# A change to a kernel

A Trainium2 kernel in raw Bass. Each change is traced through the code before it is run; then its result is given, and at the end why.

## The inputs

From the reference program:

~~~python
kernel_name = 'mk_xattn_seq_d2_seqx_r4_b05c26'
~~~

The reference program's inputs, by name, type and shape:

~~~text
x: float32 [16, 512, 256]
ctx_1024: float32 [16, 1601, 256]
mask_BxSxS2_ik1: int32 [16, 512, 1601]
mask_1xS2_bf0: bool [1, 1601]
L0_xattn_Wq: float32 [256, 256]
L0_xattn_bq: float32 [256]
L0_xattn_Wk: float32 [256, 256]
L0_xattn_bk: float32 [256]
L0_xattn_Wv: float32 [256, 256]
L0_xattn_bv: float32 [256]
L0_xattn_Wo: float32 [256, 256]
L0_xattn_bo: float32 [256]
L0_xattn_ln_g: float32 [256]
L0_xattn_ln_b: float32 [256]
L1_xattn_m_norm_w: float32 [256]
L1_xattn_in_proj_w: float32 [256, 1288]
L1_xattn_conv_w: float32 [768, 4]
L1_xattn_conv_b: float32 [768]
L1_xattn_dt_bias: float32 [8]
L1_xattn_A_log: float32 [8]
L1_xattn_D_skip: float32 [8]
L1_xattn_gnorm_w: float32 [512]
L1_xattn_out_proj_w: float32 [512, 256]
L1_xattn_ca_ln_w: float32 [256]
L1_xattn_ca_ln_b: float32 [256]
L1_xattn_Wq: float32 [256, 256]
L1_xattn_Wk: float32 [256, 256]
L1_xattn_Wv: float32 [256, 256]
L1_xattn_Wo: float32 [256, 256]
~~~

## The kernel

This version passes the check below. Parts that the changes do not touch are left out, as marked.

~~~python
from contextlib import ExitStack
import concourse.bass as bass
from concourse import mybir
F32 = mybir.dt.float32
BF16 = mybir.dt.bfloat16
F32R = mybir.dt.float32r
I32 = mybir.dt.int32
U8 = mybir.dt.uint8
ALU = mybir.AluOpType
ACT = mybir.ActivationFunctionType
AX = mybir.AxisListType
P = 128
H0, HD0 = 16, 16
H1, HD1 = 8, 32
GH = 4
G0, G1 = H0 // GH, H1 // GH
NG = G0 + G1
HM, PD, NS = 8, 64, 128
DI = HM * PD
TAPS = 4
MASKED = -(2.0 ** 100)
PADDED = -(2.0 ** 120)
EPS = 1e-5
NPART = 3
TERMS = ((0, 0), (0, 1), (1, 0), (1, 1), (0, 2), (2, 0))
KROWS = len(TERMS) * HD0
SROWS = KROWS + NPART
# ... lines 28 to 32 left out
ATANH = [1.0 / n for n in (17, 15, 13, 11, 9, 7, 5, 3)]
def xattn_mamba(nc, x, xt, ctxt, mask, maskt, mask1, wq0, bq0, wk0, bk0, wv0, bv0, wo0, bo0, ln_g, ln_b,
                norm_w, w_in, conv_w, conv_b, dt_bias, a_log, d_skip, gnorm_w, w_out, ca_w, ca_b,
                wq1, wk1, wv1, wo1, out):
    B, T, D = x.shape
    S = ctxt.shape[2]
    QT = T // P
    DT = D // P
    KT = -(-S // P)
    SP = KT * P
    LAST = S - (KT - 1) * P
    SE = S + S % 2
    NCHUNK = -(-SE // 512)
    CW = -(-SE // (2 * NCHUNK)) * 2
    CHUNKS = [(c, min(CW, SE - c)) for c in range(0, SE, CW)]
    KCH = [(c, min(CW, S - c)) for c in range(0, S, CW)]
    NC = len(CHUNKS)
    VW = HD0 + 1
    VROW = H0 * VW + 32 - VW
    PAIRED = [min(c, SE - CW) for c in range(0, SE, CW)]
    RAW = GH * QT * NC
    NENT = G0 * (RAW + 1) + NC + 1
    NCOUNT = G0 * (RAW + 1)
    UNITS = GH * QT * NC // 2
    NENT1 = G1 * UNITS + 1
    NPJ0 = DT + NC + NC + KT
    NPJ = 2 * NPJ0
    NPIECE = QT * NC + KT + 1
    NCH = 2 * DI // P // 2 + 2
    XT = DI // P
    DCONST = 16
    LEAD = 1
    NLOAD = 23
    NRELOAD = 3
    NCONST = 16
    NROWS = GH + 1 + 3 * G1 + G0 - 1
    SPN = 7 + len(ATANH) + 2
    CORDER = [XT, XT + 1] + list(range(XT))
    with ExitStack() as ctx:
        def sb(name, shape, dt):
            return ctx.enter_context(nc.sbuf_tensor(name, shape, dt))
        def sem(name):
            return ctx.enter_context(nc.semaphore(name))
# ... lines 76 to 96 left out
        ident = sb("ident", [P, P], F32)
        identb = sb("identb", [P, P], BF16)
        upto = sb("upto", [P, P], F32)
        after = sb("after", [P, P], F32)
# ... lines 101 to 126 left out
        def at(name, shape, dt):
            n = 1
            for s in shape[1:]:
                n *= s
            off = place[0]
            place[0] += -(-n * (2 if dt is BF16 else 4) // 32) * 32
            return nc.alloc_sbuf_tensor_at(name, shape, dt, offset=off)
# ... lines 134 to 151 left out
        def at_offset(name, shape, dt, off):
            return nc.alloc_sbuf_tensor_at(name, shape, dt, offset=off)
        def by_head(ap):
            return ap.rearrange("p (h n) -> p h n", h=GH)
        KS = [at_offset("KS0", [P, GH, SP], BF16, k_first)]
        QS = [at_offset("QS0", [P, GH, T], BF16, q_first)]
# ... lines 158 to 162 left out
        PR = at("PR", [P, 2, GH, T], F32)
# ... lines 164 to 181 left out
        GM = at("GM", [P, P], F32)
# ... lines 183 to 198 left out
        krows = nc.dram_tensor("const_krows", (3, GH * SP), BF16, kind="Internal").ap()
        krows1 = nc.dram_tensor("const_krows1", (3, GH * SP), F32, kind="Internal").ap()
        ps = ctx.enter_context(nc.psum_tensor("ps", [P, 8, 512], F32))
# ... lines 202 to 211 left out
        s_proj = sem("s_proj")
# ... lines 213 to 218 left out
        s_vfree = sem("s_vfree")
# ... lines 220 to 233 left out
        s_raw = sem("s_raw")
        s_rawfree = sem("s_rawfree")
        s_mx = sem("s_mx")
        s_nm = sem("s_nm")
# ... lines 238 to 279 left out
        s_cum = sem("s_cum")
        s_Ecb = sem("s_Ecb")
        s_G = sem("s_G")
        s_GM = sem("s_GM")
# ... lines 284 to 312 left out
        def alone(eng):
            eng.nop(nofuse=True)
        PJ = []
        for layer in range(2):
# ... lines 317 to 322 left out
            else:
                SECOND, LASTQ = k[0] + v[:KT - 3] + k[1] + v[KT - 3:], q
# ... lines 325 to 329 left out
        def rests(b, item):
            if item[0] == 0:
                return b * NREST + rest_index[item] - len(K1)
            return b * NREST + rest_index[item] + NREST0
        BACK_AT = (8, 13, 18, 23)
# ... lines 335 to 343 left out
        ENTRIES = []
# ... lines 345 to 356 left out
        for kind, _, _ in ENTRIES:
            counted.append(counted[-1] + (kind in ("raw", "turn")))
        assert counted[-1] == NCOUNT
        SLOTS = 6
        FIRST1 = ENTRIES.index(("raw", 1, 0))
        CUTS = [(0, 61, 0, KT - 1)], [(61, FIRST1, 2, 4), (FIRST1, FIRST1 + 48, 5, KT - 1)], \
# ... lines 363 to 376 left out
        BACK_STEPS = {t: [ENTRIES[e][2] for slot in range(SLOTS) for e in beside[1].get((t, slot), ())
# ... lines 378 to 381 left out
        NSETS = 3
        assert len(ENTRIES1) == NENT1
        def raw1_place(k):
            h, i, c = k // (QT * NC // 2), k // (NC // 2) % QT, k % (NC // 2)
            return h, i, c, (PAIRED[2 * c], PAIRED[2 * c + 1])
        OUT_BANK = [0, 1, 3, 2]
        STACK = [2 * len(TERMS) * 16 + (16 if gi == 0 else 0) for gi in range(G0)]
        STACK1 = len(TERMS1) * 16
        NMX = 4
        PIECES = [(0, i, c, n) for i in range(QT) for c, n in KCH]
        PIECES += [(1, i, 0, T) for i in range(KT - 1)] + [(1, KT - 1, 0, T // 2), (1, KT - 1, T // 2, T // 2)]
        assert len(PIECES) == NPIECE and NPIECE % 2 == 0
        HALF = NPIECE // 2
        PIECE1, PIECE2, PIECE3 = 2, 10, 14
        def piece_dram(b, piece):
            kind, i, c, n = piece
            if kind == 0:
                return mask[b, i * P:(i + 1) * P, c:c + n], P, n
            rows = P if i < KT - 1 else LAST
            return maskt[b, i * P:i * P + rows, c:c + n], rows, n
        FRONT_EVERY = 7
        V_LN = (KT - 4) * 3 // 4 + 1
        V_IN = KT - 4 - V_LN
        block = ctx.enter_context(nc.Block())
        @block.sync
        def _(sp):
# ... lines 408 to 442 left out
            def load_pieces(b, bnext, lo, hi, first):
                for n in range(lo, hi):
                    src, rows, w = piece_dram(bnext, PIECES[n])
                    if not first or n >= 2:
                        sp.wait_ge(s_conv, n - 1 if first else (b + 1) * NPIECE + n - 1)
                        alone(sp)
                    sp.dma_start(stage[0:rows, n % 2, 0:w], src).then_inc(s_stage[n % 2], 16)
            def load_ctx(bnext):
                sp.dma_start(ctxs[:, :, :], ctxt[bnext].rearrange("(k p) n -> p k n", p=P)).then_inc(s_ctx, 16)
            def load_xt(bnext):
                sp.dma_start(xt_s, xt[bnext].rearrange("(k p) n -> p k n", p=P)).then_inc(s_xt, 16)
# ... lines 454 to 466 left out
            def maxima_row(b, gi):
                sp.wait_ge(s_mrow, b * G0 + gi + 1)
                alone(sp)
                sp.dma_start(QS[gi][KROWS:SROWS, :, :], mrow[gi % 2][:, :]).then_inc(s_mload[gi], 16)
            def stack_k1(b, g):
                sp.wait_ge(s_restfree, rests(b, K1[NC * (g + 1) - 1]) + 1)
                alone(sp)
                for n, (kpart, qpart) in enumerate(TERMS1):
                    sp.dma_start(f(KS1[g][HD1 * n:HD1 * (n + 1), :, 0:S]), f(khl1[:, kpart, 0:S])).then_inc(s_k1[g], 16)
            def stack_q1(b, g):
                sp.wait_ge(s_q1, b * DT + g + 1)
                alone(sp)
                for n, (kpart, qpart) in enumerate(TERMS1):
                    sp.dma_start(f(QS1[g][HD1 * n:HD1 * (n + 1), :, :]), f(q1hl[:, g, qpart, :])).then_inc(s_qs1[g], 16)
            def maxima_row1(b, g):
                sp.wait_ge(s_mrow1, b * G1 + g + 1)
                alone(sp)
                for e in range(NPART1):
                    sp.dma_start(f(QS1[g][MROW1 + 1 + e:MROW1 + 2 + e, :, :]), f(mrow1[g][16 * e:16 * e + 16, :]))\
                        .then_inc(s_mload1[g], 16)
            for first in (*s_stack, *s_mload, *s_k1, *s_qs1, *s_mload1, s_out):
                sp.nop(nofuse=True).then_inc(first, LEAD)
            load_ctx(0)
            load_xt(0)
# ... lines 491 to 506 left out
            for gi in range(2):
                stack(0, gi)
            load_pieces(None, 0, 0, NPIECE, True)
            maxima_row(0, 0)
            sp.wait_ge(s_restfree, NREST0)
# ... lines 512 to 565 left out
        def _(pool):
# ... lines 567 to 589 left out
            def convert(n, count):
                kind, i, c, w = PIECES[n]
                rows = P if kind == 0 or i < KT - 1 else LAST
                dst = maskq[:, i, c:c + w] if kind == 0 else maskk[0:rows, i, c:c + w]
                pool.wait_ge(s_stage[n % 2], count)
                alone(pool)
                nc.gpsimd.tensor_scalar(dst, stage[0:rows, n % 2, 0:w], 0.0, MASKED, ALU.is_equal, ALU.mult)\
                    .then_inc(s_conv, 1)
            def pad_masks():
                nc.gpsimd.memset(maskq[:, :, S:SE], PADDED)
                nc.gpsimd.memset(maskk[:, KT - 1, :], PADDED).then_inc(s_vfix, 1)
# ... lines 601 to 622 left out
            def zero_pads(i):
                nc.gpsimd.memset(KS[i][0:KROWS, :, S:SP], 0.0).then_inc(s_slot, 1)
# ... lines 625 to 636 left out
            with pool.Fori(0, B) as b:
# ... lines 638 to 672 left out
                def spread_a(c):
                    if c > 0:
                        pool.wait_ge(s_D, b * QT + c)
                        if c > 1:
                            pool.wait_ge(s_cum, b * (QT - 1) + c - 1)
                    nc.gpsimd.tensor_tensor(
                        aU[:, :, :], aa[:, c, :].unsqueeze(2).broadcast_to([P, HM, P]),
                        upto[:, :].unsqueeze(1).broadcast_to([P, HM, P]), ALU.mult).then_inc(s_au, 1)
                spread_a(0)
                for c in range(QT):
                    if c > 0:
                        pool.wait_ge(s_Ecb, b * (QT - 1) + c)
                        nc.gpsimd.tensor_tensor(
                            Ce[:, :, :], Ce[:, :, :],
# ... lines 687 to 726 left out
                def piece(n):
                    convert(n, (b + 1) * 16 * HALF + 16 * (n // 2 + 1))
# ... lines 729 to 747 left out
        def _(pe):
# ... lines 749 to 751 left out
            def project(b, item, bank, before):
                layer, kind, i = item
                if before is None:
                    pass
                elif before == (0, "v", before[2]):
                    pe.wait_ge(s_projfree, b * KT + before[2] + 1)
                elif before == (1, "v", before[2]):
                    pe.wait_ge(s_vfree, b * KT + before[2] + 1)
                else:
                    pe.wait_ge(s_rest, rests(b, before) + 1)
                for k in range(DT):
                    if kind == "q":
                        o = ps[:, bank, 0:T]
                        l = (wq0_s, wq1_s)[layer][:, k, i * P:(i + 1) * P]
                        r = (xt_s, xn)[layer][:, k, :]
                    elif kind == "k":
                        c, w = KCH[i[1]]
                        o = ps[:, bank, 0:w]
                        l = (wk0_s, wk1_s)[layer][:, k, i[0] * P:(i[0] + 1) * P]
                        r = ctxs[:, k, c:c + w]
                    else:
                        rows = P if i < KT - 1 else LAST
                        o = ps[0:rows, bank, 0:D]
                        l = ctxs[:, k, i * P:i * P + rows]
                        r = (wv0_s, wv1_s)[layer][:, k, :]
                    mm = pe.matmul(o, l, r, start=(k == 0), stop=(k == DT - 1))
                mm.then_inc(s_proj, 1)
            def left(b, e):
                while e >= 0 and ENTRIES[e][0] == "turn1" and isinstance(b, int):
                    e -= 1
                if e < 0:
                    pe.wait_ge(s_rawfree, LEAD + b * NCOUNT)
                elif ENTRIES[e][0] == "back":
                    pe.wait_ge(s_rest, rests(b, BACK[ENTRIES[e][2]]) + 1)
                elif ENTRIES[e][0] == "turn1":
                    pe.wait_ge(s_mrow1, b * G1)
                else:
                    pe.wait_ge(s_rawfree, LEAD + b * NCOUNT + counted[e] + 1)
            def entry(b, e):
                kind, gi, k = ENTRIES[e]
                bank = 4 + e % 2
                if kind == "raw" and k == 0:
                    pe.wait_ge(s_stack[gi], LEAD + (b + 1) * STACK[gi])
                    pe.wait_ge(s_slot, b * G0 + gi + 1)
                left(b, e - 2)
                if kind == "back":
                    project(b, BACK[k], bank, None)
                    return
                if kind == "turn1":
                    pe.wait_ge(s_nm1, b * G1)
                    pe.transpose(ps[0:NPART1 * 16, bank, 0:P], f(nm1[:, :]), ident[:, :]).then_inc(s_t1, 1)
                    return
                if kind == "turn":
                    pe.wait_ge(s_nm, b * G0 + gi + 1)
                    pe.matmul(ps[0:NPART * 16, bank, 0:P], nm0[:, :], identb[:, :], start=True, stop=True)\
                        .then_inc(s_raw, 1)
                    return
                h, i, c = k // (QT * NC), k // NC % QT, k % NC
                c0, w = CHUNKS[c]
                pe.matmul(ps[:, bank, 0:w], QS[gi][0:KROWS, h, i * P:(i + 1) * P], KS[gi][0:KROWS, h, c0:c0 + w],
                          start=True, stop=True).then_inc(s_raw, 1)
            def entry1(b, n):
                kind, g, k = ENTRIES1[n]
                bank = 2 * (n % NSETS)
                if kind == "raw" and k == 0:
                    pe.wait_ge(s_k1[g], LEAD + (b + 1) * STACK1)
                    pe.wait_ge(s_k1pad, 2 * G1 * (b + 1))
                    pe.wait_ge(s_qs1[g], LEAD + (b + 1) * STACK1)
                if n >= NSETS:
                    pe.wait_ge(s_r1free, LEAD + b * NENT1 + n - NSETS + 1)
                if kind == "turn":
                    pe.wait_ge(s_nm1, b * G1 + g + 1)
                    pe.transpose(ps[0:NPART1 * 16, bank, 0:P], f(nm1[:, :]), ident[:, :]).then_inc(s_r1, 1)
                    return
                h, i, _, cc = raw1_place(k)
                for e in range(2):
                    mm = pe.matmul(ps[:, bank + e, 0:CW], QS1[g][0:MROW1 + 1, h, i * P:(i + 1) * P],
                                   KS1[g][0:MROW1 + 1, h, cc[e]:cc[e] + CW], start=True, stop=True)
                mm.then_inc(s_r1, 1)
            def scores(b, gi, t, between):
                for half in range(2):
                    n = (gi * KT + t) * 2 + half
                    if n >= 2:
                        pe.wait_ge(s_p, b * 2 * NG * KT + n - 1)
                    for e in range(2):
                        h = 2 * half + e
                        o = ps[:, 2 * half + e, :]
                        if gi < G0:
                            pe.matmul(o, KS[gi][0:SROWS, h, t * P:(t + 1) * P], QS[gi][0:SROWS, h, :],
                                      start=True, stop=False)
                            mm = pe.matmul(o, identb[:, :], maskk[:, t, :], start=False, stop=True)
                        else:
                            mm = pe.matmul(o, KS1[gi - G0][0:SROWS1, h, t * P:(t + 1) * P], QS1[gi - G0][0:SROWS1, h, :],
                                           start=True, stop=True)
                        if e == 1:
                            mm.then_inc(s_s, 1)
                        between(t, h)
            def times_v(b, gi, t, between):
                if t == 0:
                    if gi == G0:
                        pe.wait_ge(s_vfree, (b + 1) * KT)
                    else:
                        pe.wait_ge(s_ctxn, LEAD + b * NG + gi)
                    if gi > G0:
                        pe.wait_ge(s_scopy, b * G1 + gi - G0)
                if gi == 0:
                    pe.wait_ge(s_projfree, b * KT + t + 1)
                pe.wait_ge(s_p, b * 2 * NG * KT + (gi * KT + t + 1) * 2)
                for j in range(GH):
                    if gi < G0:
                        h = gi * GH + j
                        l = v0[:, t, h * VW:h * VW + 32]
                    else:
                        h = (gi - G0) * GH + j
                        l = v1[:, t, h * HD1:(h + 1) * HD1]
                    mm = pe.matmul(ps[32 * j:32 * j + 32, 6, :], l, PR[:, t % 2, j, :],
                                   start=(t == 0), stop=(t == KT - 1), tile_position=(0, 32 * j))
                if gi >= G0:
                    between(t + 1, 4)
                    for j in range(GH):
                        mm = pe.matmul(ps[32 * j:32 * j + 32, 7, :], ones[:, 0:32], PR[:, t % 2, j, :],
                                       start=(t == 0), stop=(t == KT - 1), tile_position=(0, 32 * j))
                mm.then_inc(s_pv, 1)
                if gi < G0:
                    between(t + 1, 4)
                between(t + 1, 5)
            def sums(b, gi):
                if gi < G0:
                    pe.wait_ge(s_ctxn, LEAD + b * NG + gi + 1)
                    pe.wait_ge(s_projfree, (b + 1) * KT)
                    if gi > 0:
                        pe.wait_ge(s_norm, LEAD + b * NG + gi)
                    src, pk = ctxn[:, gi, :], pick0
                else:
                    pe.wait_ge(s_scopy, b * G1 + gi - G0 + 1)
                    src, pk = rs[:, :], pick1
                for i in range(QT):
                    mm = pe.matmul(ps[32 * i:32 * i + 32, 7, 0:P], pk[:, :], src[:, i * P:(i + 1) * P], start=True, stop=True,
                                   tile_position=(0, 32 * i))
                mm.then_inc(s_sum, 1)
            def spread(b, gi, i):
                n = b * (G0 + 1) * QT + min(gi, G0) * QT
                if i == 0:
                    pe.wait_ge(s_rs, b * NG + gi + 1)
                else:
                    pe.wait_ge(s_spread, n + i)
                r = slice(32 * i, 32 * i + 32)
                pe.matmul(ps[:, 7, i * P:(i + 1) * P], sel[r, :], rsm[r, :], start=True, stop=True,
                          tile_position=(32 * i, 0)).then_inc(s_spread, 1)
            def group(b, gi):
                pos = gi - G0 if gi >= G0 else gi + G1
                be = b + 1 if gi >= G0 else b
                def between(t, slot):
                    if t == 1 and 0 < gi < G0 and slot < QT:
                        spread(b, gi - 1, slot)
                    for e in beside[pos].get((t, slot), ()):
                        entry(be, e)
                if gi < G0:
                    pe.wait_ge(s_mload[gi], LEAD + (b + 1) * 16)
                    pe.wait_ge(s_stack[gi], LEAD + (b + 1) * STACK[gi])
                    pe.wait_ge(s_slot, b * G0 + gi + 1)
                else:
                    pe.wait_ge(s_mload1[gi - G0], LEAD + (b + 1) * 16 * NPART1)
                for t in range(KT + 1):
                    if t < KT:
                        scores(b, gi, t, between)
                    if t == 0 and 0 < gi < G0:
                        sums(b, gi - 1)
                    if gi == 0 and t < KT:
                        project(b, V0[t], 7, V0[t - 1] if t else None)
                    if t >= 1:
                        times_v(b, gi, t - 1, between)
                    else:
                        between(0, 4)
                        between(0, 5)
            def window_sums(b, c):
                pe.wait_ge(s_au, b * QT + c + 1)
                pe.wait_ge(s_dec, b + 1)
                if c > 1:
                    pe.wait_ge(s_Ecb, b * (QT - 1) + c - 1)
                elif c == 1:
                    pe.wait_ge(s_Ld, b * QT + 1)
                for e in range(2):
                    mm = pe.matmul(ps[:, 4 + e, :], after[:, :], aU[:, 4 * e:4 * e + 4, :], start=True, stop=True)
                mm.then_inc(s_D, 1)
            def whole_decays(b):
                pe.wait_ge(s_a, b + 1)
                pe.wait_ge(s_rawfree, LEAD + (b + 1) * NCOUNT)
                av = aa[:, :, :].rearrange("p c h -> p (c h)")
                pe.matmul(ps[:, 4, 0:QT * HM], after[:, :], av, start=True, stop=True)
                pe.matmul(ps[:, 4, QT * HM:2 * QT * HM], ones[:, :], av, start=True, stop=True).then_inc(s_dps, 1)
            for first in (s_pv, s_yp):
                pe.nop(nofuse=True).then_inc(first, LEAD)
            pe.wait_ge(s_xt, 16)
            pe.wait_ge(s_ctx, 16)
            for n, item in enumerate(FRONT):
                project(0, item, pj_bank[item], FRONT[n - 2] if n >= 2 else None)
            for e in ALONE0:
                entry(0, e)
            with pe.Fori(0, B) as b:
                pe.wait_ge(s_fin, LEAD + b * QT)
                pe.wait_ge(s_conv, (b + 1) * NPIECE)
                pe.wait_ge(s_vfix, 2 + 2 * b)
                for g in range(G0):
                    group(b, g)
                sums(b, G0 - 1)
                pe.wait_ge(s_wl, 16 * NRELOAD * (b + 1))
                second = list(SECOND)
                def fill(n):
                    for _ in range(n):
                        k = len(SECOND) - len(second)
                        item = second.pop(0)
                        project(b, item, pj_bank[item], SECOND[k - 2] if k >= 2 else None)
                def project_out(wo, lo, hi, n, gi=None):
                    for i in range(QT):
                        if gi is not None:
                            spread(b, gi, i)
                        for g in range(lo, hi):
                            mm = pe.matmul(ps[:, i, 0:D], ctxn[:, g, i * P:(i + 1) * P], wo[:, g, :],
                                           start=(g == 0), stop=(g == n - 1))
                        if hi == n:
                            mm.then_inc(s_o, 1)
                pe.wait_ge(s_p, (b * NG + G0) * KT * 2)
                project_out(wo0_s, 0, G0 - 1, G0, G0 - 1)
                fill(1)
                pe.wait_ge(s_norm, LEAD + b * NG + G0)
                project_out(wo0_s, G0 - 1, G0, G0)
                fill(1)
                fill(NC - 2 + V_LN)
                pe.wait_ge(s_y, QT * (b + 1))
                for i in range(QT):
                    pe.wait_ge(s_xs, b * QT + i + 1)
                    for k in range(DT):
                        mm = pe.transpose(ps[:, k, i * P:(i + 1) * P], xs[:, i, k * P:(k + 1) * P], ident[:, :])
                mm.then_inc(s_xst, 1)
                fill(1)
                pe.wait_ge(s_xn, DT * (b + 1))
                for j in range(1 + NCH + XT):
                    bank = (2 + j) % 4
                    if j == NCH + 1:
                        whole_decays(b)
                    elif j == NCH + 2:
                        window_sums(b, 0)
                    if j == 4:
                        pe.wait_ge(s_sp, b * SPN + 1)
                    elif j >= 5:
                        pe.wait_ge(s_rawcp, b * NCH + j - 4)
                    if j == 0:
                        for i in range(QT):
                            for k in range(DT):
                                mm = pe.matmul(ps[:, bank, i * HM:(i + 1) * HM], xn[:, k, i * P:(i + 1) * P],
                                               win_s[:, k, 2 * DI + 2 * NS:2 * DI + 2 * NS + HM],
                                               start=(k == 0), stop=(k == DT - 1))
                    else:
                        c0 = DI + CORDER[j - 1] * P if j <= NCH else (j - 1 - NCH) * P
                        for k in range(DT):
                            mm = pe.matmul(ps[:, bank, :], win_s[:, k, c0:c0 + P], xn[:, k, :],
                                           start=(k == 0), stop=(k == DT - 1))
                    mm.then_inc(s_in, 1)
                fill(V_IN)
                for c in range(QT):
                    cs = slice(c * P, (c + 1) * P)
                    nb = b * QT + c
                    if c > 0:
                        window_sums(b, c)
                    if c == 0:
                        pe.wait_ge(s_xc, NCH * (b + 1))
                        pe.wait_ge(s_zs, XT * (b + 1))
                    if c > 0:
                        pe.wait_ge(s_dx, nb)
                        pe.wait_ge(s_btok, b * (QT - 1) + min(c, QT - 1))
                    if c > 0:
                        pe.wait_ge(s_GM, nb)
                    pe.matmul(ps[:, 1, 0:P], xc[:, NCH - 2, cs], xc[:, NCH - 1, cs], start=True, stop=True)\
                        .then_inc(s_G, 1)
                    for i in range(XT):
                        mm = pe.transpose(ps[:, 0, i * P:(i + 1) * P], xc[:, i, cs], ident[:, :])
                    mm.then_inc(s_tok, 1)
                    if c < QT - 1:
                        pe.wait_ge(s_h, LEAD + b * (QT - 1) + c)
                        pe.transpose(ps[:, 3, 0:P], xc[:, NCH - 2, cs], ident[:, :]).then_inc(s_bt, 1)
                    if c > 0:
                        pe.wait_ge(s_Ld, nb + 1)
                        for e in range(2):
                            mm = pe.matmul(ps[:, 4 + e, :], ones[:, :], aU[:, 4 * e:4 * e + 4, :],
                                           start=True, stop=True)
                        mm.then_inc(s_cum, 1)
                    fill(1)
                    pe.wait_ge(s_M, nb + 1)
                    pe.wait_ge(s_dx, nb + 1)
                    if c > 0:
                        pe.wait_ge(s_yt, nb * XT)
                        pe.wait_ge(s_CE, b * (QT - 1) + c)
                        pe.wait_ge(s_h, LEAD + b * (QT - 1) + c)
                    for h in range(HM):
                        i, e = h // 2, h % 2
                        o = ps[64 * e:64 * e + 64, 2, i * P:(i + 1) * P]
                        mm = pe.matmul(o, dx[:, h * PD:(h + 1) * PD], Ld[:, h, :], start=True, stop=(c == 0),
                                       tile_position=(0, 64 * e))
                        if c > 0:
                            mm = pe.matmul(o, Hst[:, h * PD:(h + 1) * PD], Ce[:, h, :], start=False, stop=True,
                                           tile_position=(0, 64 * e))
                    mm.then_inc(s_yp, 1)
                    if c < QT - 1:
                        pe.wait_ge(s_dx2, b * (QT - 1) + c + 1)
                        pe.wait_ge(s_btok, b * (QT - 1) + c + 1)
                        if c > 0:
                            pe.wait_ge(s_h, LEAD + b * (QT - 1) + c)
                        pe.matmul(ps[:, 3, :], btok[:, :], dx2[:, :], start=True, stop=True).then_inc(s_hp, 1)
                def project_block(i):
                    for k in range(XT):
                        mm = pe.matmul(ps[:, OUT_BANK[i], 0:D], yt[:, k, i * P:(i + 1) * P], wout_s[:, k, :],
                                       start=(k == 0), stop=(k == XT - 1))
                    mm.then_inc(s_op, 1)
                pe.wait_ge(s_g, b * QT + QT - 1)
                pe.wait_ge(s_h, LEAD + (b + 1) * (QT - 1))
                for i in range(QT - 1):
                    project_block(i)
                pe.wait_ge(s_g2, QT * (b + 1))
                for i in range(QT):
                    for k in range(XT):
                        mm = pe.matmul(ps[:, 4, i:i + 1], zs[:, k, i * P:(i + 1) * P], ones[:, 0:1],
                                       start=(k == 0), stop=(k == XT - 1))
                mm.then_inc(s_op, 1)
                project_block(QT - 1)
                fill(3)
                assert not second
                pe.wait_ge(s_blk, QT * (b + 1))
                for i in range(QT):
                    pe.wait_ge(s_xs1, b * QT + i + 1)
                    for k in range(DT):
                        mm = pe.transpose(ps[:, 2 + k, i * P:(i + 1) * P], xs1[:, i, k * P:(k + 1) * P], ident[:, :])
                mm.then_inc(s_xst1, 1)
                pe.wait_ge(s_xn1, DT * (b + 1))
                for item in LASTQ:
                    project(b, item, pj_bank[item], None)
                front = list(FRONT)
                def forward():
                    n = len(FRONT) - len(front)
                    item = front.pop(0)
                    if n == 0:
                        pe.wait_ge(s_xt, 16 * (b + 2))
                        pe.wait_ge(s_ctx, 16 * (b + 2))
                        pe.wait_ge(s_vfree, (b + 1) * KT)
                    project(b + 1, item, pj_bank[item], FRONT[n - 2] if n >= 2 else None)
                pe.wait_ge(s_q1, (b + 1) * DT)
                for n in range(NENT1):
                    entry1(b, n)
                    if n % FRONT_EVERY == FRONT_EVERY - 1 and front:
                        forward()
                assert not front
                pe.wait_ge(s_rest, rests(b + 1, FRONT[-1]) + 1)
                pe.wait_ge(s_r1free, LEAD + (b + 1) * NENT1)
                for g in range(G1):
                    group(b, G0 + g)
                pe.wait_ge(s_norm, LEAD + b * NG + NG - 1)
                pe.wait_ge(s_p, (b + 1) * NG * KT * 2)
                sums(b, NG - 1)
                project_out(wo1_s, 0, G1 - 1, G1, NG - 1)
                pe.wait_ge(s_norm, LEAD + b * NG + NG)
                project_out(wo1_s, G1 - 1, G1, G1)
        @block.scalar
        def _(act):
            act.wait_ge(s_w, 16 * (NLOAD + GH))
            nc.scalar.activation(a_c, a_c, ACT.Exp).then_inc(s_aconst, 1)
            act.wait_ge(s_dconst, DCONST)
            def take(b, item, bank):
                layer, kind, i = item
                n = rests(b, item)
                if kind == "q":
                    for slot in (2 * i, 2 * i + 1):
                        act.wait_ge(s_stack[slot], LEAD + b * STACK[slot])
                    dst, src, r, bias = qhl[:, i, 0, :], ps[:, bank, 0:T], rest[:, 0:T], bq_c[:, i:i + 1]
                else:
                    c, w = KCH[i[1]]
                    src, r = ps[:, bank, 0:w], rest[:, 0:w]
                    if layer == 0:
                        for slot in range(2):
                            if i[0] == 0:
                                act.wait_ge(s_stack[2 + slot], LEAD + b * STACK[2 + slot])
                            else:
                                act.wait_ge(s_stack[slot], LEAD + (b + 1) * STACK[slot])
                        if i[0] == 0:
                            for g in range(G1):
                                act.wait_ge(s_k1[g], LEAD + b * STACK1)
                        dst, bias = khl[:, 0, c:c + w], bk_c[:, i[0]:i[0] + 1]
                    else:
                        if i[0] == 0:
                            for slot in range(2, G0):
                                act.wait_ge(s_stack[slot], LEAD + (b + 1) * STACK[slot])
                        else:
                            act.wait_ge(s_k1[0], LEAD + (b + 1) * STACK1)
                        dst, bias = khl1[:, 0, c:c + w], 0.0
                act.wait_ge(s_proj, b * NPJ + pj_index[item] + 1)
                nc.scalar.activation(dst, src, ACT.Identity, bias=bias)
                if not isinstance(n, int) or n > 0:
                    act.wait_ge(s_restfree, n)
                nc.scalar.activation(r, src, ACT.Identity, bias=bias).then_inc(s_rest, 1)
            def take_second(b, item):
                layer, kind, i = item
                if kind == "k":
                    take(b, item, pj_bank[item])
                    return
                act.wait_ge(s_proj, b * NPJ + pj_index[item] + 1)
                rows = P if i < KT - 1 else LAST
                nc.scalar.activation(v1[0:rows, i, :], ps[0:rows, pj_bank[item], 0:D], ACT.Copy).then_inc(s_vfree, 1)
            def take_q1(b, item):
                act.wait_ge(s_proj, b * NPJ + pj_index[item] + 1)
                nc.scalar.activation(q1hl[:, item[2], 0, :], ps[:, pj_bank[item], 0:T], ACT.Copy, scale=keep1_c)\
                    .then_inc(s_q1hi, 1)
            def window_decays(b, c):
                nb = b * QT + c
                act.wait_ge(s_D, nb + 1)
                act.wait_ge(s_yp, LEAD + nb)
                nc.scalar.activation(Ld[:, :, :].rearrange("p h t -> p (h t)"),
                                     ps[:, 4:6, :].rearrange("p a n -> p (a n)"), ACT.Exp).then_inc(s_Ld, 1)
            def exponentials(b, gi):
                scale = (HD0 if gi < G0 else HD1) ** -0.5
                for t in range(KT):
                    if gi == G0 + 1:
                        for j in BACK_STEPS[t]:
                            take(b + 1, BACK[j], 4 + ENTRIES.index(("back", 0, j)) % 2)
                    act.wait_ge(s_pv, LEAD + b * NG * KT + max(gi * KT + t - 1, 0))
                    for half in range(2):
                        act.wait_ge(s_s, b * 2 * NG * KT + (gi * KT + t) * 2 + half + 1)
                        nc.scalar.activation(PR[:, t % 2, 2 * half:2 * half + 2, :], ps[:, 2 * half:2 * half + 2, :],
                                             ACT.Exp, scale=scale).then_inc(s_p, 1)
                act.wait_ge(s_pv, LEAD + b * NG * KT + (gi + 1) * KT)
                g = gi if gi < G0 else gi - G0
                if gi >= G0:
                    act.wait_ge(s_norm, LEAD + b * NG + gi)
                    nc.scalar.activation(rs[:, :], ps[:, 7, :], ACT.Copy).then_inc(s_scopy, 1)
                nc.scalar.activation(ctxn[:, g, :], ps[:, 6, :], ACT.Copy).then_inc(s_ctxn, 1)
            act.nop(nofuse=True).then_inc(s_ctxn, LEAD)
            for item in FRONT:
                take(0, item, pj_bank[item])
            for j, item in enumerate(BACK):
                take(0, item, 4 + ENTRIES.index(("back", 0, j)) % 2)
            with act.Fori(0, B) as b:
                for gi in range(G0):
                    exponentials(b, gi)
                second = list(SECOND)
                def fill(n):
                    for _ in range(n):
                        take_second(b, second.pop(0))
                fill(NC + V_LN)
                act.wait_ge(s_xst, b + 1)
                for k in range(DT):
                    nc.scalar.activation(xn[:, k, :], ps[:, k, :], ACT.Copy, scale=nw_c[:, k:k + 1]).then_inc(s_xn, 1)
                def copy_raw(n):
                    bank = (3 + n) % 4
                    act.wait_ge(s_in, b * (1 + NCH + XT) + 2 + n)
                    if n < 2:
                        act.wait_ge(s_pad, b + 1)
                    else:
                        act.wait_ge(s_conv4, b * NCH + n - 1)
                    nc.scalar.activation(rawc[:, n % 2, TAPS - 1:TAPS - 1 + T], ps[:, bank, :], ACT.Copy)\
                        .then_inc(s_rawcp, 1)
                fill(1)
                copy_raw(0)
                copy_raw(1)
                act.wait_ge(s_sp, b * SPN + 2)
                nc.scalar.activation(sp_t[:, 2, :], sp_t[:, 1, :], ACT.Exp).then_inc(s_spe, 1)
                for n in range(NCH):
                    act.wait_ge(s_conv4, b * NCH + n + 1)
                    if n >= 2:
                        act.wait_ge(s_xc, b * NCH + n - 1)
                    nc.scalar.activation(th[:, n % 2, :], xc[:, CORDER[n], :], ACT.Tanh).then_inc(s_th, 1)
                    if n + 2 < NCH:
                        copy_raw(n + 2)
                    if n == NCH - 4:
                        act.wait_ge(s_dps, b + 1)
                        nc.scalar.activation(dec[:, :, :].rearrange("p a n -> p (a n)"),
                                             ps[:, 4, 0:2 * QT * HM], ACT.Exp).then_inc(s_dec, 1)
                    elif n == NCH - 2:
                        window_decays(b, 0)
                for n in range(XT):
                    act.wait_ge(s_in, b * (1 + NCH + XT) + 2 + NCH + n)
                    if n < 2:
                        act.wait_ge(s_xc, b * NCH + NCH - 1 + n)
                    else:
                        act.wait_ge(s_zs, b * XT + n - 1)
                    nc.scalar.activation(th[:, n % 2, :], ps[:, (3 + NCH + n) % 4, :], ACT.Tanh, scale=0.5)\
                        .then_inc(s_zth, 1)
                fill(V_IN)
                def square(c):
                    act.wait_ge(s_g, b * QT + c + 1)
                    cs = slice(c * P, (c + 1) * P)
                    nc.scalar.activation(zs[:, :, cs], yt[:, :, cs], ACT.Square).then_inc(s_g2, 1)
                for c in range(QT):
                    nb = b * QT + c
                    if c > 0:
                        window_decays(b, c)
                    if c < QT - 1:
                        act.wait_ge(s_bt, b * (QT - 1) + c + 1)
                        if c > 0:
                            act.wait_ge(s_hp, b * (QT - 1) + c)
                        nc.scalar.activation(btok[:, :], ps[:, 3, 0:P], ACT.Copy).then_inc(s_btok, 1)
                    if c > 0:
                        act.wait_ge(s_cum, b * (QT - 1) + c)
                        nc.scalar.activation(Ce[:, :, :].rearrange("p h t -> p (h t)"),
                                             ps[:, 4:6, :].rearrange("p a n -> p (a n)"), ACT.Exp)\
                            .then_inc(s_Ecb, 1)
                        square(c - 1)
                    fill(1)
                square(QT - 1)
                fill(3)
                act.wait_ge(s_xst1, b + 1)
                for k in range(DT):
                    nc.scalar.activation(xn[:, k, :], ps[:, 2 + k, :], ACT.Identity, bias=cab_c[:, k:k + 1],
                                         scale=caw_c[:, k:k + 1]).then_inc(s_xn1, 1)
                for item in LASTQ:
                    take_q1(b, item)
                for item in FRONT:
                    take(b + 1, item, pj_bank[item])
                for g in range(G1):
                    exponentials(b, G0 + g)
        @block.vector
        def _(dve):
            nconst = [0]
            def const(ins):
                ins.then_inc(s_dconst, 1)
                nconst[0] += 1
            const(nc.vector.memset(vbuf[:, :], 0.0))
            const(nc.vector.memset(maskk[0:3, :, :], 1.0))
            const(nc.vector.memset(m1src[0:3, :], 1.0))
            dve.wait_ge(s_w, 16 * (NLOAD + GH))
            dve.wait_ge(s_const, NCONST)
            const(nc.vector.tensor_copy(identb[:, :], ident[:, :]))
            const(nc.vector.tensor_scalar(cw_c, cw_c, 0.5, None, ALU.mult))
            const(nc.vector.tensor_scalar(cb_c, cb_c, 0.5, None, ALU.mult))
            dve.wait_ge(s_aconst, 1)
            const(nc.vector.tensor_scalar(a_c, a_c, -1.0, None, ALU.mult))
            for k in range(XT):
                const(nc.vector.tensor_scalar(wout_s[:, k, :], wout_s[:, k, :], gw_c[:, k:k + 1], None, ALU.mult))
            const(nc.vector.tensor_reduce(small[:, 0:1], mask1_s, AX.X, ALU.min))
            dve.wait_ge(s_dconst, nconst[0])
            const(nc.vector.memset(m1src[0:1, S:SP], PADDED))
            const(nc.vector.tensor_scalar(keep1_c, small[:, 0:1], -1.0, 1.0, ALU.mult, ALU.add))
            dve.wait_ge(s_dconst, nconst[0])
            const(nc.vector.tensor_scalar(m1src[0:1, 0:S], mask1_s[0:1, :], keep1_c[0:1, :], MASKED, ALU.mult, ALU.mult))
            const(nc.vector.memset(small[:, 1:2], 0.0))
            assert nconst[0] == DCONST, nconst[0]
            dve.wait_ge(s_dconst, DCONST)
            def take_v0(b, i):
                dve.wait_ge(s_proj, b * NPJ + pj_index[V0[i]] + 1)
                rows = P if i < KT - 1 else LAST
                nc.vector.tensor_tensor(
                    v0[0:rows, i, 0:H0 * VW].rearrange("p (h c) -> p h c", c=VW)[:, :, 0:HD0],
                    ps[0:rows, 7, 0:D].rearrange("p (h c) -> p h c", c=HD0),
                    bv_s[0:rows, :].rearrange("p (h c) -> p h c", c=HD0), ALU.add).then_inc(s_projfree, 1)
            def low_q1(b, item):
                i = item[2]
                dve.wait_ge(s_q1hi, b * DT + i + 1)
                nc.vector.scalar_tensor_tensor(out=q1hl[:, i, 1, :], in0=ps[:, pj_bank[item], 0:T], scalar=keep1_c,
                                               in1=f(q1hl[:, i, 0, :]), op0=ALU.mult, op1=ALU.subtract)\
                    .then_inc(s_q1, 1)
            def maxima(b, gi, e):
                n = b * G0 + gi
                dve.wait_ge(s_rawfree, LEAD + b * NCOUNT + counted[e] + 1)
                nc.vector.tensor_reduce(mxr[:, :], mx[:, :, :].rearrange("p c n -> p n c"), AX.X, ALU.max)\
                    .then_inc(s_mx, 1)
# ... lines 1314 to 1325 left out
            def entry(b, e):
# ... lines 1327 to 1330 left out
                if kind == "turn1":
# ... lines 1332 to 1334 left out
                    return
                dve.wait_ge(s_raw, b * NCOUNT + counted[e] + 1)
                if kind == "turn":
                    before = gi - 2 if gi >= 2 else gi + 2
                    dve.wait_ge(s_mload[before], LEAD + (b + (1 if gi >= 2 else 0)) * 16)
                    nc.vector.tensor_copy(mrow[gi % 2][:, :], ps[0:NPART * 16, src_bank, 0:P]).then_inc(s_mrow, 1)
                    dve.wait_ge(s_mrow, b * G0 + gi + 1)
                    nc.vector.memset(small[:, 1:2], 0.0).then_inc(s_rawfree, 1)
                    return
                h, i, c = k // (QT * NC), k // NC % QT, k % NC
# ... lines 1345 to 1347 left out
                nc.vector.tensor_tensor_reduce(src, src, maskq[:, i, c0:c0 + w], 1.0, -3.0e38, ALU.add, ALU.max,
                                               mx[:, c, h * QT + i:h * QT + i + 1]).then_inc(s_rawfree, 1)
                if k == RAW - 1:
                    maxima(b, gi, e)
            def maxima1(b, g, n):
                m = b * G1 + g
                dve.wait_ge(s_r1free, LEAD + b * NENT1 + n + 1)
                nc.vector.tensor_reduce(mxr[:, :], mx[:, :, :].rearrange("p c n -> p n c"), AX.X, ALU.max)\
                    .then_inc(s_mx1, 1)
                dve.wait_ge(s_mx1, 2 * m + 1)
                nc.vector.tensor_scalar(nm1[:, 0:16], mxr[:, :], -1.0, None, ALU.mult).then_inc(s_mx1, 1)
                dve.wait_ge(s_mx1, 2 * m + 2)
                nc.vector.scalar_tensor_tensor(out=nm1[:, 16:32], in0=mxr[:, :], scalar=-1.0, in1=f(nm1[:, 0:16]),
                                               op0=ALU.mult, op1=ALU.subtract).then_inc(s_nm1, 1)
            def entry1(b, n):
                kind, g, k = ENTRIES1[n]
                bank = 2 * (n % NSETS)
                dve.wait_ge(s_r1, b * NENT1 + n + 1)
                if kind == "turn":
                    dve.wait_ge(s_mload1[g], LEAD + b * 16 * NPART1)
                    nc.vector.tensor_copy(mrow1[g][:, :], ps[0:NPART1 * 16, bank, 0:P]).then_inc(s_mrow1, 1)
                    dve.wait_ge(s_mrow1, b * G1 + g + 1)
                    nc.vector.memset(small[:, 1:2], 0.0).then_inc(s_r1free, 1)
                    return
                h, i, c, _ = raw1_place(k)
                nc.vector.tensor_reduce(mx[:, 2 * c:2 * c + 2, h * QT + i], ps[:, bank:bank + 2, 0:CW], AX.X, ALU.max)\
                    .then_inc(s_r1free, 1)
                if k == UNITS - 1:
                    maxima1(b, g, n)
            def inverse(b, gi):
                n = b * NG + gi + 1
                dve.wait_ge(s_sum, b * (G0 + 1) + (gi + 1 if gi < G0 else G0 + 1))
                nc.vector.reciprocal(rsm[:, :], ps[:, 7, 0:P]).then_inc(s_rs, 1)
            def normalize(b, gi):
                n = b * NG + gi + 1
                g = gi if gi < G0 else gi - G0
                dve.wait_ge(s_spread, (b * (G0 + 1) + (gi + 1 if gi < G0 else G0 + 1)) * QT)
                dve.wait_ge(s_ctxn, LEAD + n)
                nc.vector.tensor_tensor(ctxn[:, g, :], ctxn[:, g, :], ps[:, 7, :], ALU.mult).then_inc(s_norm, 1)
            def divide(b, gi):
                n = b * NG + gi + 1
                dve.wait_ge(s_scopy, b * G1 + gi - G0 + 1)
                dve.wait_ge(s_ctxn, LEAD + n)
                dve.wait_ge(s_norm, LEAD + n - 1)
                nc.vector.reciprocal(rs[:, :], rs[:, :]).then_inc(s_rs, 1)
                dve.wait_ge(s_rs, n)
                g = gi - G0
                nc.vector.tensor_tensor(ctxn[:, g, :], ctxn[:, g, :], rs[:, :], ALU.mult).then_inc(s_norm, 1)
            def group(b, gi):
                pos = gi - G0 if gi >= G0 else gi + G1
                be = b + 1 if gi >= G0 else b
                for t in range(KT + 1):
                    for slot in range(SLOTS):
# ... lines 1401 to 1409 left out
                        for e in beside[pos].get((t, slot), ()):
                            entry(be, e)
            for first in (s_rawfree, s_r1free, s_norm, s_h, s_fin):
                dve.nop(nofuse=True).then_inc(first, LEAD)
            dve.wait_ge(s_conv, QT * NC)
            for e in ALONE0:
# ... lines 1416 to 1450 left out
                def step(ins):
                    done[0] += 1
                    ins.then_inc(s_sp, 1)
                    dve.wait_ge(s_sp, b * SPN + done[0])
# ... lines 1455 to 1493 left out
                def gate_conv(n):
                    dve.wait_ge(s_th, b * NCH + n + 1)
                    nc.vector.scalar_tensor_tensor(out=xc[:, CORDER[n], :], in0=th[:, n % 2, :], scalar=1.0,
                                                   in1=xc[:, CORDER[n], :], op0=ALU.add, op1=ALU.mult)\
                        .then_inc(s_xc, 1)
# ... lines 1499 to 1571 left out
def _by_channel(a, head_width, np):
    n = a.shape[-1]
    a = a.reshape(a.shape[:-1] + (n // (GH * head_width), GH, head_width))
    return np.ascontiguousarray(np.swapaxes(a, -1, -2).reshape(a.shape[:-3] + (n,)))
def kernel(**inputs):
# ... lines 1577 to 1601 left out
    args = [nc.dram_tensor(f"in_{k}", a.shape, mybir.dt.from_np(a.dtype), kind="ExternalInput").ap()
            for k, a in laid.items()]
    out = nc.dram_tensor("out_0", x.shape, mybir.dt.from_np(x.dtype), kind="ExternalOutput").ap()
# ... lines 1605 to 1607 left out
~~~

## The check

Each version is built for the chip and then run in the instruction-level simulator with its race detector on. The run must end, and the outputs must be finite and agree with the reference within bounds. A version can fail by a data race, a semaphore race, a deadlock, NaN or inf, wrong values, a read of memory that it has not written, or a refusal by the build. The simulator fills memory that was never written with NaN and refuses most reads of bytes that still belong to an earlier tile. The race detector takes semaphore waits and drains, with what follows from them, as order. Queue order serves between TensorE's matmuls and transposes, except in the row-tile case below; on another engine it does not order a compute instruction's write after an earlier compute instruction's read, whatever the distance. It also counts as data races, when nothing orders them, two engines on one PSUM bank and 32-partition quadrant, reads included; two matmuls from different row tiles of one tiling mode into one bank and quadrant; and two Pool instructions in which different Q7 cores both read or both write the same 16 partitions, the cores being counted from each operand's start partition. A wait on an engine's compute instruction covers its earlier compute instructions. Most reads of SBUF or PSUM bytes last written under another tensor's name are refused, padding included.

## Change 1, to the kernel above

~~~diff
--- before.py
+++ after.py
@@ -957,6 +957,9 @@
                 sums(b, G0 - 1)
                 pe.wait_ge(s_wl, 16 * NRELOAD * (b + 1))
                 second = list(SECOND)
+                def idle_work(n):
+                    for _ in range(n):
+                        pe.matmul(ps[:, 5, 0:64], identb[:, :], identb[:, 0:64], start=True, stop=True)
                 def fill(n):
                     for _ in range(n):
                         k = len(SECOND) - len(second)
@@ -978,6 +981,8 @@
                 project_out(wo0_s, G0 - 1, G0, G0)
                 fill(1)
                 fill(NC - 2 + V_LN)
+                pe.wait_ge(s_rawfree, LEAD + (b + 1) * NCOUNT)
+                idle_work(96)
                 pe.wait_ge(s_y, QT * (b + 1))
                 for i in range(QT):
                     pe.wait_ge(s_xs, b * QT + i + 1)
@@ -985,6 +990,7 @@
                         mm = pe.transpose(ps[:, k, i * P:(i + 1) * P], xs[:, i, k * P:(k + 1) * P], ident[:, :])
                 mm.then_inc(s_xst, 1)
                 fill(1)
+                idle_work(16)
                 pe.wait_ge(s_xn, DT * (b + 1))
                 for j in range(1 + NCH + XT):
                     bank = (2 + j) % 4
@@ -1076,12 +1082,15 @@
                 project_block(QT - 1)
                 fill(3)
                 assert not second
+                pe.wait_ge(s_Ecb, (b + 1) * (QT - 1))
+                idle_work(64)
                 pe.wait_ge(s_blk, QT * (b + 1))
                 for i in range(QT):
                     pe.wait_ge(s_xs1, b * QT + i + 1)
                     for k in range(DT):
                         mm = pe.transpose(ps[:, 2 + k, i * P:(i + 1) * P], xs1[:, i, k * P:(k + 1) * P], ident[:, :])
                 mm.then_inc(s_xst1, 1)
+                idle_work(24)
                 pe.wait_ge(s_xn1, DT * (b + 1))
                 for item in LASTQ:
                     project(b, item, pj_bank[item], None)
@@ -1094,6 +1103,7 @@
                         pe.wait_ge(s_ctx, 16 * (b + 2))
                         pe.wait_ge(s_vfree, (b + 1) * KT)
                     project(b + 1, item, pj_bank[item], FRONT[n - 2] if n >= 2 else None)
+                idle_work(96)
                 pe.wait_ge(s_q1, (b + 1) * DT)
                 for n in range(NENT1):
                     entry1(b, n)
~~~

### Trace

1. The diff, hunk by hunk.
 - Hunk 1 defines `idle_work(n)`: n matmuls, `identb` stationary, `identb[:, 0:64]` moving, into `ps[:, 5, 0:64]`.
 - Hunk 2 adds a wait `s_rawfree >= LEAD + (b + 1) * NCOUNT` and 96 matmuls before the `s_y` wait.
 - Hunk 3 adds 16 after the `xs` transposes and `fill(1)`.
 - Hunk 4 adds a wait `s_Ecb >= (b + 1) * (QT - 1)` and 64 before `s_blk`, then 24 after the `xs1` transposes.
 - Hunk 5 adds 96 after the `LASTQ` projections, before `s_q1`.
 - Only bank 5 is written; no semaphore is incremented.

2. Operand legality. `identb` is BF16 [128,128] in SBUF, and the output is 128 partitions by 64 fp32 columns, 256 bytes inside one bank. DVE writes it with `tensor_copy(identb[:, :], ident[:, :])`, then waits `s_dconst >= DCONST` before its LEAD nop on `s_rawfree`. PE passes `s_rawfree` waits in `left` before the loop, and `scores` already reads `identb`. Legal and initialised.

3. Sizes used below. `ctxn` and the head counts give D = 256, so DT = 2; `OUT_BANK` has four places, QT = 4, T = 512. G0 = 4, G1 = 2.

4. Bank 5 before hunk 2. `entry` uses `bank = 4 + e % 2`. Could DVE still be reading a raw score there? The added wait needs every counted entry of batch b. For b = 0 that is 1 + NCOUNT. DVE increments `s_rawfree` on the `tensor_tensor_reduce` that reads a raw entry, and on a memset after the copy for a turn, with a wait on `s_mrow` between. `turn1` copies are earlier DVE work. Groups 0 to 3 of trip b use `be = b`, so no later batch's entry is open. "back" entries are read by ACT in `take`, during group G0+1 of the previous trip or in the prologue; PE has already waited `s_p >= (b * NG + G0) * KT * 2`, later ACT work. Closed.

5. Can that wait hang? `whole_decays` later waits the same value. More directly, group 3 waits `s_mload[3]`, which follows the DVE copy of the last turn; DVE then needs only its own memset. All entries were issued by PE before the wait. No cycle.

6. Does `fill` share bank 5? The `pj_bank` lines are left out. In the printed chunk loop, `fill(1)` follows the cumulative matmuls into `ps[:, 4 + e, :]` while ACT reads `ps[:, 4:6, :]`, with only a wait on SECOND two items earlier. Bank 4 or 5 would already overwrite that read; banks 0 to 3 are in use by `s_tok`, `s_G`, `s_yp` and `s_hp` work. SECOND therefore sits in 6 and 7.

7. Hunk 3. The transposes write banks 0 and 1, which ACT reads into `xn`. Bank 5 has no reader until `window_sums(b, 0)` writes it with `start=True` and signals `s_D`. Between TensorE writes here, program order is kept: the Trainium skill (TensorE) states that matmuls start and complete in program order. The cleared written-bits matter to no open group.

8. Hunk 4. Bank 5's ACT readers are `window_decays` for c = 0..3 and the `Ce` exponentials for c = 1..3. The latter increment `s_Ecb` three times a trip, so for b = 0 the wait is 3, for b = 1 it is 6. The third follows `window_decays(b, 3)` on ACT. Its producer `s_cum` was issued in the chunk loop, so no hang. The norm sums use bank 4 columns only. Parts of the DVE stream are left out; no printed line has it reading bank 5 here.

9. The 24 matmuls: transposes are in banks 2 and 3, ACT reads those; bank 5 stays without a reader.

10. Hunk 5: is a `LASTQ` result in bank 5, still awaiting `take_q1` or `low_q1`? The mapping is unseen. The printed lines do not settle it: `s_xn1` follows ACT's `fill(3)`, and `forward` writes after `s_q1`. This is not proof; it is the one unresolved place.

11. After hunk 5, `entry1` n = 2 uses banks 4 and 5. Its matmuls write columns 0:CW with `start=True` and signal `s_r1` afterwards; DVE reads only after that. A same-engine overwrite, full array in both cases, so no row-tile conflict.

12. Last trip: b = B-1 waits B * NCOUNT + 1 and 3B, both reached by that trip's own work. The counters only grow, and no increment is added.

13. Forecast: pass. The riskiest access is the first write into bank 5 against DVE's score reads, closed by `pe.wait_ge(s_rawfree, LEAD + (b + 1) * NCOUNT)`; the second is against ACT's `Ce` read, closed by the `s_Ecb` wait. The residual doubt is the hidden bank of `LASTQ`.

Verdict before the run: it passes the check (chance of passing: 88 in 100).

### Result

The version passed the check. It also gave the right result on a Trainium2 chip.

## Why change 1 passed

A near version failed with a data race:

~~~text
PsumBankConflict: PSUM bank conflict (core 0): Activation READ(ps) and the earlier PE WRITE(ps) both use PSUM bank 7, partitions 0-31, and nothing orders them: the earlier instruction is PE instruction #1015 and engine Activation is only synchronized with PE instructions through #998.
Prior Instruction I-3645 :  PE Matmult out=[dt.float32@ps_set+4032:[[4096, 128], [1, 64]]] in=[dt.bfloat16@identb_set:[[128, 128], [1, 64]], dt.bfloat16@identb_set:[[128, 128], [1, 128]]] start_tensor_calc=True stop_tensor_calc=True tile_size=(128, 128) tile_position=(0, 0) 
[cut]
~~~

From that version to this one:

~~~diff
--- before.py
+++ after.py
@@ -960,5 +960,5 @@
                 def idle_work(n):
                     for _ in range(n):
-                        pe.matmul(ps[:, 7, 448:512], identb[:, :], identb[:, 0:64], start=True, stop=True)
+                        pe.matmul(ps[:, 5, 0:64], identb[:, :], identb[:, 0:64], start=True, stop=True)
                 def fill(n):
                     for _ in range(n):
@@ -982,4 +982,5 @@
                 fill(1)
                 fill(NC - 2 + V_LN)
+                pe.wait_ge(s_rawfree, LEAD + (b + 1) * NCOUNT)
                 idle_work(96)
                 pe.wait_ge(s_y, QT * (b + 1))
@@ -1001,5 +1002,4 @@
                         pe.wait_ge(s_sp, b * SPN + 1)
                     elif j >= 5:
-                        idle_work(12)
                         pe.wait_ge(s_rawcp, b * NCH + j - 4)
                     if j == 0:
@@ -1044,5 +1044,4 @@
                         mm.then_inc(s_cum, 1)
                     fill(1)
-                    idle_work(24)
                     pe.wait_ge(s_M, nb + 1)
                     pe.wait_ge(s_dx, nb + 1)
@@ -1084,4 +1083,5 @@
                 fill(3)
                 assert not second
+                pe.wait_ge(s_Ecb, (b + 1) * (QT - 1))
                 idle_work(64)
                 pe.wait_ge(s_blk, QT * (b + 1))
~~~

The added matmuls write `ps[:, 5, 0:64]`, and bank 5 has other readers: DVE on raw scores and in the copy for a turn, ACT on BACK projections and on `ps[:, 4:6, :]`. Each site comes after the earlier reads of bank 5 and before the next real write to it. `pe.wait_ge(s_rawfree, LEAD + (b + 1) * NCOUNT)` puts the first 96 after the last counted score read. The BACK reads precede the `s_p` value already waited on. `pe.wait_ge(s_Ecb, (b + 1) * (QT - 1))` puts the 64 after the third `Ce` read, and the c = 3 `window_decays` read comes earlier on ACT.

The near version wrote `ps[:, 7, 448:512]`. The message names that PE write and an ACT read of bank 7, with ACT synchronized only through PE #998 while the matmul is #1015. Which ACT instruction and which site is not printed; likely it is a `take` or `take_second` read of a `fill` projection, whose `s_proj` wait does not cover the later matmul. Unused columns give no protection: the deciding rule, from the check and the PSUM page, goes by bank and quadrant.

The removed calls matter too. With bank 5, `idle_work(12)` in the j loop would also run after `window_sums(b, 0)`, and `idle_work(24)` after the cumulative sums, in a bank that ACT may not yet have read (not run).

The trace in hindsight. The forecast was right. Steps 4 and 8 decided it: they tie the first write to `s_rawfree` and the fourth hunk's writes to `s_Ecb`, with values 1 + NCOUNT for b = 0, and 3 and 6 for the first two trips, all of which recount. Step 6 inferred banks 6 and 7 for SECOND with `pj_bank` left out; the near message agrees with an ACT reader in bank 7 but does not name it. Step 10 left the `LASTQ` bank open, and the pass settles that no conflict is seen there. Step 4 on `turn1` and step 8 on DVE rested on left-out lines, and step 11's "full array in both cases" rested on an unprinted row count.

To carry over. When filler matmuls are added to a kernel, list every other engine that reads or writes the chosen PSUM bank and require a wait (or other order that follows from waits and drains) covering its last access before each site, since unused columns of a bank give no protection. Also check that no site falls between a real write to that bank and its read.
